# A change to a kernel

A Trainium2 kernel in raw Bass. Each change is traced through the code before it is run; then its result is given, and at the end why.

## The inputs

From the reference program:

~~~python
kernel_name = 'mk_gnn_ffn_d1_gnn_r8_9b7e7c'
~~~

The reference program's inputs, by name, type and shape:

~~~text
x: float32 [1250, 768]
src: int32 [21250]
dst: int32 [21250]
L0_gnn_W1: float32 [1024, 768]
L0_gnn_att_src1: float32 [8, 128]
L0_gnn_att_dst1: float32 [8, 128]
L0_gnn_b1: float32 [1024]
L0_gnn_W2: float32 [768, 1024]
L0_gnn_att_src2: float32 [1, 768]
L0_gnn_att_dst2: float32 [1, 768]
L0_gnn_b2: float32 [768]
L0_ffn_fc1_w: float32 [384, 768]
L0_ffn_fc1_b: float32 [384]
L0_ffn_fc2_w: float32 [768, 384]
L0_ffn_fc2_b: float32 [768]
L0_ffn_gate_pair: float32 [6, 2, 768]
L0_ffn_atom_in_w: float32 [5, 384, 768]
L0_ffn_atom_in_b: float32 [5, 384]
L0_ffn_atom_out_w: float32 [5, 768, 384]
L0_ffn_atom_out_b: float32 [5, 768]
L0_ffn_balance_bias: float32 [6, 2]
~~~

## The kernel

This version passes the check below. Parts that the changes do not touch are left out, as marked.

~~~python
from contextlib import ExitStack
import concourse.bass as bass
from concourse import mybir
F32 = mybir.dt.float32
F16 = mybir.dt.float16
I32 = mybir.dt.int32
ACT = mybir.ActivationFunctionType
ALU = mybir.AluOpType
RMAX = bass.bass_isa.ReduceOp.max
N, D = 1250, 768
H, C = 8, 128
HC = H * C
FH = 384
NE = 21250
NP = 125
NT = N // NP
NG = NT // 2
GW = 2 * NP
CE = 125
NCH = NE // CE
NS = NCH // 2
NQ = (NS + 1) // 2
RING = 4
KD, KC, KF = D // 128, HC // 128, FH // 128
HALF = D // 2
NCLS, NATOM = 6, 5
SLOPE = 0.2
EPS = 1e-16
LN_EPS = 1e-5
NORM_EPS = 1e-12
FLOOR = -1e29
BANKS3 = [(0, 500), (500, 500), (1000, 250)]
TBANK = [0, 1, 6, 7, 0]
TFREE = [0, -3, -2, -1, 1]
ATOM_SRC = [(0, 3), (0, 4), (1, 3), (1, 4), (2, 3), (2, 4)]
def ds(start, size):
    return bass.ds(start, size)
def alone(engine):
    engine.nop(nofuse=True)
def freed(engine, semaphore, value):
    if not (isinstance(value, int) and value <= 0):
        engine.wait_ge(semaphore, value)
def rounds(engine, stop, body):
    body(0)
    with engine.Fori(1, stop) as i:
        body(i)
def at(hh, k, lag):
    kk = k - lag
    return (kk // NG) % 2, kk % NG, 2 * NG * hh + kk, 2 * hh + kk // NG
def gnn_ffn_kernel(nc, x, src_cols, dst_cols, dst_rows, W1, W1T, as1T, ad1T, b1c, W2, W2T, as2T, ad2T,
                   b2, fc1T, fc1b, fc2T, fc2b, gate_pair, atom_inT, atom_inb, atom_outT, atom_outb,
                   balance, out):
    h1_d = nc.dram_tensor("h1_scratch", (N, HC), F32).ap()
    row_d = nc.dram_tensor("src_logit_rows", (H, 2, N), F32).ap()
    lc_d = nc.dram_tensor("log_count_scratch", (N, N), F32).ap()
    ctx = ExitStack()
    with ctx:
        def sb(name, shape, dt=F32, where=ctx):
            return where.enter_context(nc.sbuf_tensor(name, shape, dt))
        def sem(name):
            return ctx.enter_context(nc.semaphore(name))
        ident = sb("ident", [128, 128])
# ... lines 63 to 65 left out
        watt1 = sb("watt1", [128, KD, 2 * H])
        watt2 = sb("watt2", [128, KC, 2])
        nad1 = sb("nad1", [NP, H, NT])
# ... lines 69 to 81 left out
        atom_w = [sb(f"atom_w{i}", [128, KD * FH], F32, w_ctx) for i in range(2)]
# ... lines 83 to 91 left out
        LC = sb("LC", [NP, NT, N])
        p1 = ExitStack()
        w1_sb = sb("w1_sb", [128, KD, HC], F32, p1)
        xT = [sb(f"xT{p}", [128, KD, NP], F32, p1) for p in range(2)]
        h1st = [sb(f"h1st{p}", [NP, HC], F32, p1) for p in range(2)]
        pad1 = sb("pad1", [128, 308], F32, p1)
        xin = [sb(f"xin{p}", [NP, D], F32, p1) for p in range(2)]
        xn = [sb(f"xn{p}", [NP, D], F32, p1) for p in range(2)]
        rows1 = sb("rows1", [H, 2, N], F32, p1)
        iota16 = sb("iota16", [CE, N], F16, p1)
        srci = sb("srci", [CE, NCH], I32, p1)
        dsti = sb("dsti", [CE, NCH], I32, p1)
        srcf = sb("srcf", [CE, NCH + 2], F32, p1)
        dstf = sb("dstf", [CE, NCH + 2], F32, p1)
        dsr = sb("dsr", [NS, 2 * CE], I32, p1)
        ohs = [sb(f"ohs{a}", [CE, N], F16, p1) for a in range(RING)]
# ... lines 108 to 126 left out
        PT = [sb(f"PT{s}", [NP, NT, GW], F32, p3) for s in range(2)]
# ... lines 128 to 130 left out
        L = [sb(f"L{r}", [NP, N], F32, p3) for r in range(4)]
# ... lines 132 to 149 left out
        gp = sb("gp", [NCLS, 2, D], F32, tok_ctx)
# ... lines 151 to 163 left out
        bo = sb("bo", [NCLS, 2, D], F32, p4)
# ... lines 165 to 174 left out
        atom_b = sb("atom_b", [128, NATOM * KF], F32, p4)
# ... lines 176 to 178 left out
        bal = sb("bal", [NCLS, 2], F32, p4)
# ... lines 180 to 186 left out
        bank = [ctx.enter_context(nc.psum_tensor(f"bank{b}", [128, 512], F32)) for b in range(8)]
        consts_made = sem("consts_made")
        att_in, w1n_in, w1_in, w2n_in, w2_in = (sem(n) for n in ("att_in", "w1n_in", "w1_in", "w2n_in", "w2_in"))
        ffn_in, bias_in, edges_in = sem("ffn_in"), sem("bias_in"), sem("edges_in")
        wattp, watt_done = sem("wattp"), sem("watt_done")
        x_in = [sem(f"x_in{p}") for p in range(2)]
        stat_step, rstd_ready, xn_ready, xt_full, xT_ready = (
            sem(n) for n in ("stat_step", "rstd_ready", "xn_ready", "xt_full", "xT_ready"))
        logit_full, logit_done, h1_full, h1_out = (sem(n) for n in ("logit_full", "logit_done", "h1_full", "h1_out"))
        h1_stored = [sem(f"h1_stored{p}") for p in range(2)]
        rows_stored = sem("rows_stored")
        span_step, span_max, spans_ready = sem("span_step"), sem("span_max"), sem("spans_ready")
        oh_ready = [sem(f"oh_ready{a}") for a in range(RING)]
        oh_used = [sem(f"oh_used{a}") for a in range(RING)]
        cnt_full, ln_done, lc_done, lc_stored = (sem(n) for n in ("cnt_full", "ln_done", "lc_done", "lc_stored"))
        head_in = [sem(f"head_in{q}") for q in range(2)]
        asb_in = [sem(f"asb_in{q}") for q in range(2)]
        nadh_done, stt_done, max_done, nm_ready = (sem(n) for n in ("nadh_done", "stt_done", "max_done", "nm_ready"))
# ... lines 205 to 207 left out
        tile_ready, h2_full, h2a_done, h2b_done = (sem(n) for n in ("tile_ready", "h2_full", "h2a_done", "h2b_done"))
# ... lines 209 to 221 left out
        atom_in_sem = [sem(f"atom_in_sem{i}") for i in range(3)]
        atom_used, cls_in, hid_done = sem("atom_used"), sem("cls_in"), sem("hid_done")
# ... lines 224 to 230 left out
        def _(sp):
            def load_x(p, t):
                sp.dma_start(xin[p][:, :], x[ds(t * NP, NP), :]).then_inc(x_in[p], 16)
            def store_h1(p, i):
                sp.wait_ge(h1_out, 2 * i + (p + 1))
                sp.dma_start(h1_d[ds((2 * i + p) * NP, NP), :], h1st[p][:, :]).then_inc(h1_stored[p], 16)
            def store_lc(p, i):
                sp.wait_ge(lc_done, 2 * i + (p + 1))
                sp.dma_start(lc_d[ds((2 * i + p) * NP, NP), :], LC[:, ds(2 * i + p, 1), :]
                             .rearrange("p t n -> p (t n)")).then_inc(lc_stored, 16)
# ... lines 241 to 253 left out
            with sp.Fori(0, NG - 1) as i:
                for p in range(2):
                    sp.wait_ge(xn_ready, 2 * i + (p + 1))
                    load_x(p, 2 * i + p + 2)
                    store_lc(p, i + 1)
                    store_h1(p, i)
            sp.wait_ge(logit_done, NT)
            sp.dma_start(row_d, rows1[:, :, :]).then_inc(rows_stored, 16)
            def load_features(q, h):
                sp.dma_start(h1s[q][:, :, :], h1_d[:, ds(h * C, C)].rearrange("(s p) c -> p s c", p=NP)
                             ).then_inc(head_in[q], 16)
            def load_logits(q, h):
                row = row_d[ds(h, 1), :, :].rearrange("a b n -> a (b n)")
                sp.dma_start(asb[q][:, :, :].rearrange("p b n -> p (b n)"), row.to_broadcast([NP, 2 * N])
                             ).then_inc(asb_in[q], 16)
# ... lines 269 to 274 left out
            for p in range(2):
                sp.wait_ge(h1_stored[p], 16 * NG)
            for q in range(2):
                load_features(q, q)
# ... lines 279 to 289 left out
            sp.wait_ge(lc_stored, 16 * NT)
            def lc_load(i):
                for j in range(2):
                    if i > 0:
                        sp.wait_ge(max5, 2 * i + j - 1)
                    t = 2 * i + j
                    sp.dma_start(LCt[j][:, :], lc_d[t * NP:(t + 1) * NP, :]).then_inc(lct_in[j], 16)
            def out_store(i):
                for j in range(2):
                    first = NCLS if i == j == 0 else 0
                    t = 2 * i + j
                    sp.wait_ge(out_done[j], i + 1)
                    sp.dma_start(out[t * NP + first:(t + 1) * NP, :], ost[j][first:NP, :]
                                 ).then_inc(out_stored[j], 16)
            lc_load(0)
            sp.dma_start(fc1_sb[:, :, :], fc1T.rearrange("(k p) n -> p k n", p=128)).then_inc(ffn_in, 16)
            sp.dma_start(fc2_sb[:, :, :], fc2T.rearrange("(k p) n -> p k n", p=128)).then_inc(ffn_in, 16)
            sp.dma_start(fc2b_sb[:, :], fc2b.to_broadcast([NP, D])).then_inc(bias_in, 16)
            sp.wait_ge(h2_full, NT)
            sp.dma_start(b2_sb[:, :], b2.to_broadcast([NP, D])).then_inc(bias_in, 16)
            lc_load(1)
            lc_load(2)
            for i in range(3, NG):
                lc_load(i)
                out_store(i - 3)
            for i in range(NG - 3, NG - 1):
                out_store(i)
            sp.wait_ge(cls_done, 1)
            sp.dma_start(out[0:NCLS, :], tok_x[:, :]).then_inc(cls_stored, 16)
            out_store(NG - 1)
            for j in range(2):
                sp.wait_ge(out_stored[j], 16 * NG)
            sp.wait_ge(cls_stored, 16)
        @block.gpsimd
        def _(pool):
            pool.memset(ident[:, :], 0.0).then_inc(consts_made, 1)
            pool.wait_ge(consts_made, 1)
            pool.affine_select(out=ident[:, :], in_=ident[:, :], compare_op=ALU.not_equal, fill=1.0,
# ... lines 328 to 330 left out
            pool.iota(iota16[:, :], pattern=[[1, N]], base=0, channel_multiplier=0,
                      allow_small_or_imprecise_dtypes=True).then_inc(consts_made, 1)
            pool.iota(tlo[:, :], pattern=[[NP, NT]], base=0, channel_multiplier=0,
                      allow_small_or_imprecise_dtypes=True).then_inc(consts_made, 1)
            pool.iota(cidx[:, 0:1], pattern=[[0, 1]], base=NS, channel_multiplier=-1,
                      allow_small_or_imprecise_dtypes=True).then_inc(consts_made, 1)
            pool.iota(cidx[:, 1:2], pattern=[[0, 1]], base=1, channel_multiplier=1,
                      allow_small_or_imprecise_dtypes=True).then_inc(consts_made, 1)
            pool.memset(powers[:, 0:1], -0.5).then_inc(powers_set, 1)
            pool.memset(powers[:, 1:4], 0.5).then_inc(powers_set, 1)
            def rstd_of(p, i):
                pool.wait_ge(stat_step, 3 * (2 * i + p) + 3)
                pool.tensor_tensor(rstd[p][:, :], var[p][:, :], powers[:, 0:1], ALU.pow).then_inc(rstd_ready, 1)
# ... lines 344 to 351 left out
            def load_x5(i, j):
                t = 2 * i + j
                pool.dma_start(x5[j][:, :], x[t * NP:(t + 1) * NP, :]).then_inc(x5_in[j], 16)
# ... lines 355 to 371 left out
            for j in range(2):
                load_x5(0, j)
            pool.wait_ge(bias_in, 16 * 4)
            add_biases(0)
            pool.wait_ge(gate_step, 5)
            pool.tensor_tensor(sr[:, :], sq[:, :], powers[0:NCLS, 1:4], ALU.pow).then_inc(gate_root, 1)
            for i in range(1, NG):
                add_biases(i)
        @block.scalar
        def _(act):
            act.wait_ge(edges_in, 48)
            act.dma_start(w1n_sb[:, :, :], W1.rearrange("(h c) d -> c h d", c=C)).then_inc(w1n_in, 16)
            act.dma_start(w1_sb[:, :, :], W1T.rearrange("(k p) n -> p k n", p=128)).then_inc(w1_in, 16)
            act.dma_start(b1_sb[:, :], b1c).then_inc(bias_in, 16)
            act.dma_start(fc1b_sb[:, :], fc1b).then_inc(bias_in, 16)
            def rows_turned(p, i):
                act.wait_ge(xt_full, 2 * i + (p + 1))
                freed(act, h1_full, 2 * i + (p - 1))
                act.copy(xT[p][:, 0:4, :], bank[3][:, 0:4 * NP].rearrange("p (k n) -> p k n", k=4))
                act.copy(xT[p][:, 4:6, :], bank[4][:, 0:2 * NP].rearrange("p (k n) -> p k n", k=2)
                         ).then_inc(xT_ready, 1)
            def log_counts(p, i):
                act.wait_ge(cnt_full, 2 * i + (p + 1))
                for b, (c0, w) in enumerate(BANKS3):
                    last = act.activation(LC[:, ds(2 * i + p, 1), c0:c0 + w].rearrange("p t n -> p (t n)"),
                                          bank[b][0:NP, 0:w], ACT.Ln, bias=tiny[:, 0:1], scale=2.0)
                last.then_inc(ln_done, 1)
            def features_out(p, i):
                act.wait_ge(h1_full, 2 * i + (p + 1))
                freed(act, h1_stored[p], 16 * i)
                for half in range(2):
                    c = act.copy(h1st[p][:, half * 512:(half + 1) * 512], bank[6 + half][0:NP, :])
                c.then_inc(h1_out, 1)
            def tile_out(i):
                for p in range(2):
                    rows_turned(p, i)
                    log_counts(p, i + 1)
                    features_out(p, i)
# ... lines 410 to 415 left out
            for p in range(2):
                features_out(p, NG - 1)
            def exp(hh, k, first=False, last=False):
                if last:
                    return
                q, g, n, h = at(hh, k, 0)
                act.wait_ge(nm_ready, n + 1)
                for j in range(2):
                    r, t = (2 * k + j) % 4, 2 * g + j
                    e = act.activation(L[r][:, :], L[r][:, :], ACT.Exp, bias=nm[q][:, t:t + 1], scale=1.0,
                                       accum_out=den[q][:, t:t + 1])
                e.then_inc(exp_done, 1)
            def evac(hh, k, first=False, last=False):
                lag = 1
                if (first and k < lag) or (last and k - lag >= 2 * NG):
                    return
                q, g, n, h = at(hh, k, lag)
                for b in range(5):
                    act.wait_ge(tb_full, NG * n + b + 1)
                    if b == 0 and not (first and k - lag < 2):
                        act.wait_ge(agg_done, n + -1)
                    act.copy(PT[(k - lag) % 2][:, 2 * b:2 * b + 2, :],
                             bank[TBANK[b]][0:NP, 0:2 * GW].rearrange("p (s n) -> p s n", s=2)
                             ).then_inc(tb_evac, 1)
            def rdb_copy(hh, k, first=False, last=False):
                lag = 2
                if (first and k < lag) or (last and k - lag >= 2 * NG):
                    return
                q, g, n, h = at(hh, k, lag)
                act.wait_ge(rdb_full, n + 1)
                if not (first and k - lag < 2):
                    act.wait_ge(mul_done, n + -1)
                i = (k - lag) % 2
                act.copy(rdb[i][:, :], bank[4 + i][:, 0:GW]).then_inc(rdb_ready, 1)
            def relu(hh, k, first=False, last=False):
                lag = 4
                if (first and k < lag) or (last and k - lag >= 2 * NG):
                    return
                q, g, n, h = at(hh, k, lag)
                act.wait_ge(mul_done, n + 1)
                act.activation(hT[:, ds(h, 1), g * GW:(g + 1) * GW].rearrange("c h n -> c (h n)"),
                               tmp[(k - lag) % 2][:, :], ACT.Relu, bias=b1_sb[:, ds(h, 1)], scale=1.0
                               ).then_inc(relu_done, 1)
            def step(hh, k, **at_end):
                evac(hh, k, **at_end)
                rdb_copy(hh, k, **at_end)
                exp(hh, k, **at_end)
                relu(hh, k, **at_end)
            act.wait_ge(bias_in, 16 * 2)
            for p in range(2):
                act.wait_ge(h1_stored[p], 16 * NG)
            for k in range(2 * NG):
                step(0, k, first=True)
            with act.Fori(1, H // 2) as hh:
                for k in range(2 * NG):
                    step(hh, k)
            for k in range(2 * NG, 2 * NG + 4):
# ... lines 473 to 477 left out
            def tile_of_hT(p, i):
                freed(act, h2_full, 2 * i + (p - 1))
                act.copy(h1Tt[p][:, :, :], hT[:, :, ds((2 * i + p) * NP, NP)]).then_inc(tile_ready, 1)
            def h2_out(p, i):
                act.wait_ge(h2_full, 2 * i + (p + 1))
                act.copy(h2[:, ds(2 * i + p, 1), 0:HALF].rearrange("p t n -> p (t n)"),
                         bank[2 * p][0:NP, 0:HALF]).then_inc(h2a_done, 1)
            tile_of_hT(0, 0)
            tile_of_hT(1, 0)
            with act.Fori(0, NG - 1) as i:
                for p in range(2):
                    h2_out(p, i)
                    tile_of_hT(p, i + 1)
            atoms = [(atom_inT, a) for a in range(NATOM)] + [(atom_outT, a) for a in range(NATOM)]
            def load_atom(s):
                which, a = atoms[s]
                if s >= 3:
                    act.wait_ge(atom_used, s - 2)
                act.dma_start(atom_w[s % 3][:, :].rearrange("p (k n) -> p k n", k=KD if s < NATOM else KF),
                              which[a].rearrange("(k p) n -> p k n", p=128)).then_inc(atom_in_sem[s % 3], 16)
            def exp_5(i):
                act.wait_ge(nm5_ready, i + 1)
                for j in range(2):
                    e = act.activation(L5[j][:, :], L5[j][:, :], ACT.Exp, bias=nm5[:, j:j + 1], scale=1.0,
                                       accum_out=den5[:, j:j + 1])
                e.then_inc(exp5, 1)
            def evac_5(i, first=False):
                for b in range(5):
                    act.wait_ge(t5_full, 5 * i + b + 1)
                    if b == 0 and not first:
                        act.wait_ge(agg5, 2 * i)
                    act.copy(PT5[:, 2 * b:2 * b + 2, :],
                             bank[b % 2][0:NP, 0:2 * GW].rearrange("p (s n) -> p s n", s=2)).then_inc(t5_evac, 1)
            def ffn_5(i, tokens=False):
                for c in range(3):
                    act.wait_ge(y_full, 3 * i + c + 1)
                    act.copy(yT[:, 2 * c:2 * c + 2, :, :], bank[(c + 1) % 2][:, 0:2 * GW]
                             .rearrange("p (k j n) -> p k j n", k=2, j=2)).then_inc(y_evac, 1)
                if tokens:
                    act.wait_ge(y_evac, 3)
                    act.copy(tokT[:, :, :], yT[:, :, 0, 0:NCLS]).then_inc(tokT_done, 1)
                act.wait_ge(hid_full, i + 1)
                for m in range(KF):
                    g = act.activation(gT[:, m, :], bank[6 + m // 2][:, (m % 2) * GW:(m % 2 + 1) * GW], ACT.Gelu,
                                       bias=fc1b_sb[:, m:m + 1], scale=1.0)
                g.then_inc(gelu_done, 1)
            def hidden_of_atoms(group, atoms_from, atoms_to):
                for a in range(atoms_from, atoms_to):
                    for m in range(KF):
                        c = HALF + (a * KF + m) * 8
                        g = act.activation(hid[:, a * KF + m, :], bank[7][:, c:c + NCLS], ACT.Gelu,
                                           bias=atom_b[:, a * KF + m:a * KF + m + 1], scale=1.0)
                    g.then_inc(hid_done, 1)
            act.dma_start(atom_b[:, :], atom_inb).then_inc(cls_in, 16)
            exp_5(0)
            for p in range(2):
                h2_out(p, NG - 1)
            act.wait_ge(h2_full, NT)
            for s in range(3):
                load_atom(s)
            act.dma_start(gp[:, :, :], gate_pair).then_inc(cls_in, 16)
            act.dma_start(bal[:, :], balance).then_inc(cls_in, 16)
            for r, rows in enumerate(([r for _, r in ATOM_SRC], [l for l, _ in ATOM_SRC])):
                for n in range(0, NCLS):
                    act.dma_start(bo[n:n + 1, r, :], atom_outb[rows[n]:rows[n] + 1, :]).then_inc(cls_in, 16)
            evac_5(0, first=True)
            exp_5(1)
            evac_5(1)
            ffn_5(0, tokens=True)
            act.wait_ge(cls_in, 16 * 15)
            hidden_of_atoms(0, 0, 3)
            for s in range(3, 6):
                load_atom(s)
            exp_5(2)
            evac_5(2)
            ffn_5(1)
            hidden_of_atoms(1, 3, NATOM)
            act.wait_ge(gate_step, 12)
            act.activation(lg[2][:, :], lg[1][:, :], ACT.Exp).then_inc(gate_exp, 1)
            for s in range(6, 8):
                load_atom(s)
            exp_5(3)
            evac_5(3)
            ffn_5(2)
            exp_5(4)
            evac_5(4)
            for s in range(8, 10):
                load_atom(s)
            ffn_5(3)
            ffn_5(4)
        @block.tensor
        def _(pe):
            def clear(begin):
                for b, (c0, w) in enumerate(BANKS3):
                    mm = pe.matmul(bank[b][0:NP, 0:w], zeros16[:, 0:NP], iota16[:, c0:c0 + w],
                                   start=begin, stop=not begin, skip_group_check=True)
                return mm
            def count_edges(p, i):
                count = pe.value_load(spans[0:1, ds(2 * i + (NT + p), 1)], min_val=1, max_val=NQ)
                before = pe.value_load(spans[0:1, ds(2 * i + (2 * NT + p), 1)], min_val=0, max_val=NQ * NT)
                freed(pe, ln_done, 2 * i + p)
                clear(True)
                with pe.Fori(0, count) as c:
                    for a in range(RING):
                        pe.wait_ge(oh_ready[a], before + c + 1)
                        for b, (c0, w) in enumerate(BANKS3):
                            mm = pe.matmul(bank[b][0:NP, 0:w], ohd[a][:, :], ohs[a][:, c0:c0 + w],
                                           start=False, stop=False, skip_group_check=True)
                        mm.then_inc(oh_used[a], 1)
                clear(False).then_inc(cnt_full, 1)
            pe.wait_ge(consts_made, 5)
            pe.wait_ge(spans_ready, 1)
# ... lines 590 to 600 left out
            def turn(p, i):
                pe.wait_ge(xn_ready, 2 * i + (p + 1))
                freed(pe, xT_ready, 2 * i + p)
                for k in range(KD):
                    b, c = (3, k) if k < 4 else (4, k - 4)
                    mm = pe.transpose(bank[b][:, c * NP:(c + 1) * NP], xn[p][:, k * 128:(k + 1) * 128],
                                      ident[0:NP, 0:NP])
                mm.then_inc(xt_full, 1)
            def logit_products(p, i):
                pe.wait_ge(xT_ready, 2 * i + (p + 1))
                freed(pe, logit_done, 2 * i + p)
                for k in range(KD):
                    pe.matmul(bank[5][0:H, 0:NP], watt1[:, k, 0:H], xT[p][:, k, :],
                              start=(k == 0), stop=(k == KD - 1))
                for k in range(KD):
                    mm = pe.matmul(bank[5][0:NP, 128:128 + H], xT[p][:, k, :], watt1[:, k, H:2 * H],
                                   start=(k == 0), stop=(k == KD - 1))
                mm.then_inc(logit_full, 1)
            def products(p, i):
                freed(pe, h1_out, 2 * i + p)
                for half in range(2):
                    for k in range(KD):
                        mm = pe.matmul(bank[6 + half][0:NP, :], xT[p][:, k, :],
                                       w1_sb[:, k, half * 512:(half + 1) * 512],
                                       start=(k == 0), stop=(k == KD - 1))
                mm.then_inc(h1_full, 1)
            def tile_products(i):
                for p in range(2):
                    turn(p, i)
                    count_edges(p, i + 1)
                    logit_products(p, i)
                    products(p, i)
            rounds(pe, NG - 1, tile_products)
            pe.wait_ge(w2n_in, 16)
            pe.wait_ge(ln_done, NT)
            for c in range(KC):
                for k in range(KD):
                    mm = pe.matmul(bank[0][:, 2 * c:2 * c + 2], w2n_sb[:, k, c * 128:(c + 1) * 128],
                                   att2[:, :, k], start=(k == 0), stop=(k == KD - 1))
            mm.then_inc(wattp, 1)
            for p in range(2):
                turn(p, NG - 1)
                logit_products(p, NG - 1)
            for p in range(2):
                products(p, NG - 1)
            def turn_bank(hh, k, b, first=False, last=False):
                lag = 1
                if (first and k < lag) or (last and k - lag >= 2 * NG):
                    return
                q, g, n, h = at(hh, k, lag)
                if b == 0:
                    pe.wait_ge(exp_done, n + 1)
                if not (first and k == lag and b < 4):
                    pe.wait_ge(tb_evac, NG * n + TFREE[b])
                for s in range(2):
                    for j in range(2):
                        mm = pe.transpose(bank[TBANK[b]][0:NP, (2 * s + j) * NP:(2 * s + j + 1) * NP],
                                          L[(2 * (k - lag) + j) % 4][:, (2 * b + s) * NP:(2 * b + s + 1) * NP],
                                          ident[0:NP, 0:NP])
                mm.then_inc(tb_full, 1)
            def aggregate(hh, k, b, first=False, last=False):
                lag = 2
                if (first and k < lag) or (last and k - lag >= 2 * NG):
# ... lines 664 to 674 left out
                if b == 4:
                    mm.then_inc(agg_done, 1)
            def spread(hh, k, first=False, last=False):
                lag = 2
                if (first and k < lag) or (last and k - lag >= 2 * NG):
# ... lines 680 to 690 left out
            def step(hh, k, **at_end):
                for b in range(4):
                    turn_bank(hh, k, b, **at_end)
                spread(hh, k, **at_end)
                aggregate(hh, k, 0, **at_end)
                turn_bank(hh, k, 4, **at_end)
                for b in range(1, 5):
                    aggregate(hh, k, b, **at_end)
            pe.wait_ge(watt_done, 3)
            pe.wait_ge(h1_out, NT)
            for k in range(2 * NG):
                step(0, k, first=True)
# ... lines 703 to 711 left out
            def second_features(p, i):
                pe.wait_ge(tile_ready, 2 * i + (p + 1))
                freed(pe, h2a_done, 2 * i + (p - 1))
                freed(pe, h2b_done, 2 * i + (p - 1))
                for b, (c0, w) in enumerate(((0, HALF), (HALF, HALF + 2))):
                    for k in range(KC):
                        mm = pe.matmul(bank[2 * p + b][0:NP, 0:w], h1Tt[p][:, k, :], w2_sb[:, k, c0:c0 + w],
                                       start=(k == 0), stop=(k == KC - 1))
                mm.then_inc(h2_full, 1)
            def spread_logits(p, i):
                pe.wait_ge(h2b_done, 2 * i + (p + 1))
                freed(pe, row_out, 2 * i + (p - 1))
                pe.matmul(bank[4 + p][0:NP, 0:NP], as2c[p][:, 0:1].to_broadcast([NP, NP]), ident[0:NP, 0:NP],
                          start=True, stop=True).then_inc(row_full, 1)
# ... lines 726 to 757 left out
            def aggregate_5(i, j):
                if j == 0:
                    pe.wait_ge(t5_evac, 5 * i + 5)
                freed(pe, x2_done[j], i)
                for b in range(2):
                    for s in range(NT):
                        mm = pe.matmul(bank[2 + 2 * j + b][0:NP, 0:HALF], PT5[:, s, j * NP:(j + 1) * NP],
                                       h2[:, s, b * HALF:(b + 1) * HALF], start=(s == 0), stop=(s == NT - 1))
                mm.then_inc(agg5, 1)
# ... lines 767 to 800 left out
            def ffn_down(i, j):
                if j == 0:
                    pe.wait_ge(gelu_done, i + 1)
                    if i < 2:
                        pe.wait_ge(hid_done, (3, NATOM)[i])
                else:
                    pe.wait_ge(out_done[0], i + 1)
                for b in range(2):
                    for m in range(KF):
                        mm = pe.matmul(bank[6 + b][0:NP, 0:HALF], gT[:, m, j * NP:(j + 1) * NP],
                                       fc2_sb[:, m, b * HALF:(b + 1) * HALF], start=(m == 0), stop=(m == KF - 1))
                mm.then_inc(ffn_full, 1)
# ... lines 813 to 848 left out
        def _(dve):
# ... lines 850 to 853 left out
            dve.wait_ge(consts_made, 8)
            dve.tensor_scalar(a1[:, :], tlo[:, :], cmax[:, 0:1], None, ALU.is_le).then_inc(span_step, 1)
            dve.tensor_scalar(a2[:, :], tlo[:, :], float(NP - 1), cmin[:, 0:1], ALU.add, ALU.is_ge
                              ).then_inc(span_step, 1)
            dve.wait_ge(span_step, 4)
            dve.tensor_tensor(a3[:, :], a1[:, :], a2[:, :], ALU.mult).then_inc(span_step, 1)
            dve.wait_ge(span_step, 5)
            dve.tensor_scalar(vv[:, 0:NT], a3[:, :], cidx[:, 0:1], None, ALU.mult).then_inc(span_step, 1)
            dve.tensor_scalar(vv[:, NT:2 * NT], a3[:, :], cidx[:, 1:2], None, ALU.mult).then_inc(span_step, 1)
            dve.memset(srcf[:, NCH:NCH + 2], -1.0)
            dve.memset(dstf[:, NCH:NCH + 2], -1.0)
# ... lines 865 to 868 left out
            dve.wait_ge(span_max, 1)
            dve.tensor_scalar(sp0[:, 0:NT], vr[0:1, 0:NT], -1.0, float(NS), ALU.mult, ALU.add).then_inc(span_step, 1)
            dve.wait_ge(span_step, 9)
            dve.tensor_scalar(sp0[:, 0:NT], sp0[:, 0:NT], float(NS - 1), None, ALU.min).then_inc(span_step, 1)
            dve.wait_ge(span_step, 10)
            dve.tensor_tensor(hi0[:, :], vr[0:1, NT:2 * NT], sp0[:, 0:NT], ALU.subtract).then_inc(span_step, 1)
            dve.wait_ge(span_step, 11)
            dve.tensor_scalar(hi0[:, :], hi0[:, :], 1.0, 0.5, ALU.max, ALU.mult).then_inc(span_step, 1)
            dve.wait_ge(span_step, 12)
            dve.tensor_scalar(hi0[:, :], hi0[:, :], 0.25, None, ALU.add).then_inc(span_step, 1)
            dve.wait_ge(span_step, 13)
            dve.tensor_scalar(hi0[:, :], hi0[:, :], 2.0 ** 23, None, ALU.add).then_inc(span_step, 1)
            dve.wait_ge(span_step, 14)
            dve.tensor_scalar(sp0[:, NT:2 * NT], hi0[:, :], -2.0 ** 23, None, ALU.add).then_inc(span_step, 1)
            dve.memset(sp0[:, 2 * NT:2 * NT + 1], 0.0).then_inc(span_step, 1)
            for t in range(1, NT):
# ... lines 885 to 889 left out
            def one_hots(p, i):
                start = dve.value_load(spans[0:1, ds(2 * i + p, 1)], min_val=0, max_val=NS - 1)
                count = dve.value_load(spans[0:1, ds(2 * i + (NT + p), 1)], min_val=1, max_val=NQ)
                before = dve.value_load(spans[0:1, ds(2 * i + (2 * NT + p), 1)], min_val=0, max_val=NQ * NT)
                with dve.Fori(0, count) as c:
                    pair = (start + 2 * c).with_bounds(min_val=0, max_val=NS - 1)
                    for a in range(RING):
                        dve.wait_ge(oh_used[a], before + c + 1)
                        dve.tensor_scalar(ohs[a][:, :], iota16[:, :], srcf[:, ds(2 * pair + a, 1)], None,
                                          ALU.is_equal)
                        dve.tensor_scalar(ohd[a][:, :], iota16[:, ds((2 * i + p) * NP, NP)],
                                          dstf[:, ds(2 * pair + a, 1)], None, ALU.is_equal
                                          ).then_inc(oh_ready[a], 1)
            def mend(p, i):
                dve.wait_ge(ln_done, 2 * i + (p + 1))
                v = LC[:, ds(2 * i + p, 1), :].rearrange("p t n -> p (t n)")
                dve.scalar_tensor_tensor(v, v, 1e30, v, ALU.mult, ALU.min).then_inc(lc_done, 1)
            def statistics(p, i):
                t = 2 * i + p
                dve.wait_ge(x_in[p], 16 * (i + 1))
                for b in range(2):
                    s = dve.bn_stats(stats[p][:, b, :], xin[p][:, b * HALF:(b + 1) * HALF])
                s.then_inc(stat_step, 1)
                dve.wait_ge(stat_step, 3 * t + 1)
                alone(dve)
                dve.bn_aggr(mv[p][:, :], stats[p][:, :, :]).then_inc(stat_step, 1)
                dve.wait_ge(stat_step, 3 * t + 2)
                dve.tensor_scalar(var[p][:, :], mv[p][:, 1:2], LN_EPS, None, ALU.add).then_inc(stat_step, 1)
            def normalise(p, i):
                t = 2 * i + p
                dve.wait_ge(rstd_ready, t + 1)
                freed(dve, xt_full, t - 1)
                dve.tensor_scalar(xn[p][:, :], xin[p][:, :], mv[p][:, 0:1], rstd[p][:, 0:1],
                                  ALU.subtract, ALU.mult).then_inc(xn_ready, 1)
            def logits_out(p, i):
                t = 2 * i + p
                dve.wait_ge(logit_full, t + 1)
                dve.tensor_copy(rows1[:, 0, ds(t * NP, NP)], bank[5][0:H, 0:NP])
                dve.tensor_scalar(rows1[:, 1, ds(t * NP, NP)], bank[5][0:H, 0:NP], SLOPE, None, ALU.mult)
                dve.tensor_scalar(nad1[:, :, ds(t, 1)].rearrange("p h t -> p (h t)"), bank[5][0:NP, 128:128 + H],
                                  SLOPE - 1.0, None, ALU.mult).then_inc(logit_done, 1)
            dve.wait_ge(spans_ready, 1)
            for p in range(2):
                one_hots(p, 0)
            statistics(0, 0)
            normalise(0, 0)
            for p in range(2):
# ... lines 937 to 940 left out
            def features(i):
                for p in range(2):
                    one_hots(p, i + 1)
                    statistics(1 - p, i + p)
                    normalise(1 - p, i + p)
                    mend(p, i + 1)
                    logits_out(p, i)
# ... lines 948 to 951 left out
            both = bank[0][:, 0:2 * KC].rearrange("p (k c) -> p k c", k=KC)
            dve.tensor_copy(watt2[:, :, :], both).then_inc(watt_done, 1)
            dve.tensor_copy(w2_sb[:, :, D:D + 2], both).then_inc(watt_done, 1)
            for p in range(2):
                logits_out(p, NG - 1)
            dve.wait_ge(lc_done, NT)
            dve.wait_ge(rows_stored, 16)
            def logits(hh, k, first=False, last=False):
                if last:
                    return
                q, g, n, h = at(hh, k, 0)
                if g == 0:
                    dve.wait_ge(asb_in[q], 16 * (hh + 1))
                    dve.tensor_copy(nadh[q][:, :], nad1[:, ds(h, 1), :].rearrange("p h t -> p (h t)")
                                    ).then_inc(nadh_done, 1)
                    dve.wait_ge(nadh_done, h + 1)
                for j in range(2):
                    r, t = (2 * k + j) % 4, 2 * g + j
                    if not (first and k < 2):
                        dve.wait_ge(tb_full, NG * n + -NG)
                    dve.scalar_tensor_tensor(L[r][:, :], asb[q][:, 1, :], nadh[q][:, t:t + 1], asb[q][:, 0, :],
                                             ALU.add, ALU.max).then_inc(stt_done, 1)
                for j in range(2):
                    r, t = (2 * k + j) % 4, 2 * g + j
                    dve.wait_ge(stt_done, 2 * n + (j + 1))
                    alone(dve)
                    dve.tensor_tensor_reduce(out=L[r][:, :], in0=L[r][:, :], in1=LC[:, t, :], scale=1.0,
                                             scalar=-3e38, op0=ALU.add, op1=ALU.max,
                                             accum_out=mx[q][:, t:t + 1]).then_inc(max_done, 1)
                dve.wait_ge(max_done, 2 * n + 2)
                dve.tensor_scalar(nm[q][:, 2 * g:2 * g + 2], mx[q][:, 2 * g:2 * g + 2], FLOOR, -1.0,
                                  ALU.max, ALU.mult).then_inc(nm_ready, 1)
            def reciprocals(hh, k, first=False, last=False):
                lag = 1
                if (first and k < lag) or (last and k - lag >= 2 * NG):
                    return
                q, g, n, h = at(hh, k, lag)
                dve.wait_ge(exp_done, n + 1)
                dve.tensor_scalar(dn[q][:, 2 * g:2 * g + 2], den[q][:, 2 * g:2 * g + 2], EPS, None, ALU.add
                                  ).then_inc(dn_done, 1)
                dve.wait_ge(dn_done, n + 1)
                dve.reciprocal(rden[q][:, 2 * g:2 * g + 2], dn[q][:, 2 * g:2 * g + 2]).then_inc(rden_ready, 1)
            def multiply(hh, k, first=False, last=False):
                lag = 3
                if (first and k < lag) or (last and k - lag >= 2 * NG):
                    return
                q, g, n, h = at(hh, k, lag)
                dve.wait_ge(agg_done, n + 1)
                dve.wait_ge(rdb_ready, n + 1)
                if not (first and k - lag < 2):
                    dve.wait_ge(relu_done, n + -1)
                i = (k - lag) % 2
                dve.tensor_tensor(tmp[i][:, :], bank[2 + i][:, 0:GW], rdb[i][:, :], ALU.mult).then_inc(mul_done, 1)
            def step(hh, k, **at_end):
                logits(hh, k, **at_end)
                reciprocals(hh, k, **at_end)
                multiply(hh, k, **at_end)
# ... lines 1009 to 1016 left out
            def h2_out(p, i):
                t = 2 * i + p
                dve.wait_ge(h2_full, t + 1)
                last = bank[2 * p + 1]
                dve.tensor_copy(as2c[p][:, :], last[0:NP, HALF:HALF + 1])
                dve.tensor_scalar(nad2[:, ds(t, 1)], last[0:NP, HALF + 1:HALF + 2], SLOPE - 1.0, None, ALU.mult)
                dve.tensor_copy(h2[:, ds(t, 1), HALF:D].rearrange("p t n -> p (t n)"), last[0:NP, 0:HALF]
                                ).then_inc(h2b_done, 1)
            def row_of(source, t, start, width):
                dve.wait_ge(row_full, t + 1)
                dve.tensor_copy(asb2[:, 0, ds(start, width)], source[0:NP, 0:width])
                dve.tensor_scalar(asb2[:, 1, ds(start, width)], source[0:NP, 0:width], SLOPE, None, ALU.mult
                                  ).then_inc(row_out, 1)
            def tile_row(p, i):
                row_of(bank[4 + p], 2 * i + p, (2 * i + p) * NP, NP)
# ... lines 1032 to 1041 left out
            def reciprocals_5(i):
                dve.wait_ge(exp5, i + 1)
                dve.tensor_scalar(dn5[:, :], den5[:, :], EPS, None, ALU.add).then_inc(dn5_done, 1)
                dve.wait_ge(dn5_done, i + 1)
                dve.reciprocal(rden5[:, :], dn5[:, :]).then_inc(rden5_done, 1)
# ... lines 1047 to 1088 left out
            def out_5(i, j, first=False):
                dve.wait_ge(ffn_full, 2 * i + (j + 1))
                dve.wait_ge(x2f_done[j], i + 1)
                if not first:
                    dve.wait_ge(out_stored[j], 16 * i)
                for b in range(2):
                    c = slice(b * HALF, (b + 1) * HALF)
                    s = dve.tensor_tensor(ost[j][:, c], bank[6 + b][0:NP, 0:HALF], x2f[j][:, c], ALU.add)
                s.then_inc(out_done[j], 1)
            steps = [0]
            def link(ins):
                steps[0] += 1
                ins.then_inc(gate_step, 1)
                dve.wait_ge(gate_step, steps[0])
            def save_tokens():
                dve.wait_ge(y_ready, 1)
                dve.tensor_copy(tok_y[:, :], y5[0][0:NCLS, :])
                dve.tensor_copy(tok_x[:, :], x2[0][0:NCLS, :]).then_inc(tok_saved, 1)
# ... lines 1107 to 1123 left out
            def gate_weights():
                dve.wait_ge(gate_exp, 1)
                link(dve.tensor_reduce(g1[1][:, :], lg[2][:, :], mybir.AxisListType.X, ALU.add))
                link(dve.reciprocal(g1[2][:, :], g1[1][:, :]))
                link(dve.tensor_scalar(lg[3][:, :], lg[2][:, :], g1[2][:, 0:1], None, ALU.mult))
                link(dve.tensor_tensor(g1[3][:, :], lg[3][:, 1:2], lg[3][:, 0:1], ALU.is_gt))
                link(dve.tensor_scalar(g1[4][:, :], g1[3][:, :], -1.0, 1.0, ALU.mult, ALU.add))
                link(dve.tensor_tensor(g1[5][:, :], g1[3][:, :], lg[3][:, 1:2], ALU.mult))
                link(dve.tensor_tensor(g1[0][:, :], g1[4][:, :], lg[3][:, 0:1], ALU.mult))
            def pick_hidden():
                dve.wait_ge(pick_zero, 1)
                dve.wait_ge(hid_done, NATOM)
                for n, (l, r) in enumerate(ATOM_SRC):
                    for a_from, a_to in ((l, r), (r, l)):
                        dve.tensor_copy(pick[:, a_to, :, n], hid[:, a_from * KF:(a_from + 1) * KF, n]
                                        ).then_inc(pick_done, 1)
            def add_route(r, used, weight):
                dve.wait_ge(atom_used, used)
                for b in range(2):
                    c = slice(b * HALF, (b + 1) * HALF)
                    s = dve.tensor_tensor(cw[:, r, c], bank[6 + b][0:NCLS, 0:HALF], bo[:, r, c], ALU.add)
                s.then_inc(cand_read, 1)
                dve.wait_ge(cand_read, 2 - r)
                return dve.scalar_tensor_tensor(tok_x[:, :], cw[:, r, :], weight[:, 0:1], tok_x[:, :],
                                                ALU.mult, ALU.add)
# ... lines 1149 to 1184 left out
def kernel(**inputs):
# ... lines 1186 to 1218 left out
    for name, value in fed.items():
        value = np.ascontiguousarray(value)
        arrays[f"in_{name}"] = value
        args.append(nc.dram_tensor(f"in_{name}", value.shape, mybir.dt.from_np(value.dtype), kind="ExternalInput").ap())
    out = nc.dram_tensor("out_0", (N, D), F32, kind="ExternalOutput").ap()
# ... lines 1224 to 1227 left out
~~~

## The check

Each version is built for the chip and then run in the instruction-level simulator with its race detector on. The run must end, and the outputs must be finite and agree with the reference within bounds. A version can fail by a data race, a semaphore race, a deadlock, NaN or inf, wrong values, a read of memory that it has not written, or a refusal by the build. The simulator fills memory that was never written with NaN and refuses most reads of bytes that still belong to an earlier tile.

## Change 1, to the kernel above

~~~diff
--- before.py
+++ after.py
@@ -98,6 +98,7 @@
         xin = [sb(f"xin{p}", [NP, D], F32, p1) for p in range(2)]
         xn = [sb(f"xn{p}", [NP, D], F32, p1) for p in range(2)]
         rows1 = sb("rows1", [H, 2, N], F32, p1)
+        tile_rows = [sb(f"tile_rows{p}", [2 * H, NP], F32, p1) for p in range(2)]
         iota16 = sb("iota16", [CE, N], F16, p1)
         srci = sb("srci", [CE, NCH], I32, p1)
         dsti = sb("dsti", [CE, NCH], I32, p1)
@@ -192,7 +193,8 @@
         x_in = [sem(f"x_in{p}") for p in range(2)]
         stat_step, rstd_ready, xn_ready, xt_full, xT_ready = (
             sem(n) for n in ("stat_step", "rstd_ready", "xn_ready", "xt_full", "xT_ready"))
-        logit_full, logit_done, h1_full, h1_out = (sem(n) for n in ("logit_full", "logit_done", "h1_full", "h1_out"))
+        logit_full, logit_rows, column_full, logit_done, h1_full, h1_out = (
+            sem(n) for n in ("logit_full", "logit_rows", "column_full", "logit_done", "h1_full", "h1_out"))
         h1_stored = [sem(f"h1_stored{p}") for p in range(2)]
         rows_stored = sem("rows_stored")
         span_step, span_max, spans_ready = sem("span_step"), sem("span_max"), sem("spans_ready")
@@ -257,7 +259,7 @@
                     load_x(p, 2 * i + p + 2)
                     store_lc(p, i + 1)
                     store_h1(p, i)
-            sp.wait_ge(logit_done, NT)
+            sp.wait_ge(logit_rows, NT)
             sp.dma_start(row_d, rows1[:, :, :]).then_inc(rows_stored, 16)
             def load_features(q, h):
                 sp.dma_start(h1s[q][:, :, :], h1_d[:, ds(h * C, C)].rearrange("(s p) c -> p s c", p=NP)
@@ -301,19 +303,41 @@
                     sp.wait_ge(out_done[j], i + 1)
                     sp.dma_start(out[t * NP + first:(t + 1) * NP, :], ost[j][first:NP, :]
                                  ).then_inc(out_stored[j], 16)
+            atoms = [(atom_inT, a) for a in range(NATOM)] + [(atom_outT, a) for a in range(NATOM)]
+            def load_atom(s):
+                which, a = atoms[s]
+                if s >= 3:
+                    sp.wait_ge(atom_used, s - 2)
+                sp.dma_start(atom_w[s % 3][:, :].rearrange("p (k n) -> p k n", k=KD if s < NATOM else KF),
+                             which[a].rearrange("(k p) n -> p k n", p=128)).then_inc(atom_in_sem[s % 3], 16)
             lc_load(0)
+            sp.dma_start(atom_b[:, :], atom_inb).then_inc(cls_in, 16)
             sp.dma_start(fc1_sb[:, :, :], fc1T.rearrange("(k p) n -> p k n", p=128)).then_inc(ffn_in, 16)
             sp.dma_start(fc2_sb[:, :, :], fc2T.rearrange("(k p) n -> p k n", p=128)).then_inc(ffn_in, 16)
             sp.dma_start(fc2b_sb[:, :], fc2b.to_broadcast([NP, D])).then_inc(bias_in, 16)
+            lc_load(1)
             sp.wait_ge(h2_full, NT)
             sp.dma_start(b2_sb[:, :], b2.to_broadcast([NP, D])).then_inc(bias_in, 16)
-            lc_load(1)
+            for s in range(3):
+                load_atom(s)
+            sp.dma_start(gp[:, :, :], gate_pair).then_inc(cls_in, 16)
+            sp.dma_start(bal[:, :], balance).then_inc(cls_in, 16)
+            for r, rows in enumerate(([r for _, r in ATOM_SRC], [l for l, _ in ATOM_SRC])):
+                for n in range(0, NCLS):
+                    sp.dma_start(bo[n:n + 1, r, :], atom_outb[rows[n]:rows[n] + 1, :]).then_inc(cls_in, 16)
             lc_load(2)
-            for i in range(3, NG):
-                lc_load(i)
-                out_store(i - 3)
-            for i in range(NG - 3, NG - 1):
-                out_store(i)
+            for s in range(3, 6):
+                load_atom(s)
+            lc_load(3)
+            out_store(0)
+            for s in range(6, 8):
+                load_atom(s)
+            lc_load(4)
+            out_store(1)
+            for s in range(8, 10):
+                load_atom(s)
+            out_store(2)
+            out_store(3)
             sp.wait_ge(cls_done, 1)
             sp.dma_start(out[0:NCLS, :], tok_x[:, :]).then_inc(cls_stored, 16)
             out_store(NG - 1)
@@ -452,6 +476,10 @@
                 if (first and k < lag) or (last and k - lag >= 2 * NG):
                     return
                 q, g, n, h = at(hh, k, lag)
+                if first and k == lag:
+                    act.wait_ge(bias_in, 16 * 2)
+                    for p in range(2):
+                        act.wait_ge(h1_stored[p], 16 * NG)
                 act.wait_ge(mul_done, n + 1)
                 act.activation(hT[:, ds(h, 1), g * GW:(g + 1) * GW].rearrange("c h n -> c (h n)"),
                                tmp[(k - lag) % 2][:, :], ACT.Relu, bias=b1_sb[:, ds(h, 1)], scale=1.0
@@ -461,9 +489,6 @@
                 rdb_copy(hh, k, **at_end)
                 exp(hh, k, **at_end)
                 relu(hh, k, **at_end)
-            act.wait_ge(bias_in, 16 * 2)
-            for p in range(2):
-                act.wait_ge(h1_stored[p], 16 * NG)
             for k in range(2 * NG):
                 step(0, k, first=True)
             with act.Fori(1, H // 2) as hh:
@@ -488,13 +513,6 @@
                 for p in range(2):
                     h2_out(p, i)
                     tile_of_hT(p, i + 1)
-            atoms = [(atom_inT, a) for a in range(NATOM)] + [(atom_outT, a) for a in range(NATOM)]
-            def load_atom(s):
-                which, a = atoms[s]
-                if s >= 3:
-                    act.wait_ge(atom_used, s - 2)
-                act.dma_start(atom_w[s % 3][:, :].rearrange("p (k n) -> p k n", k=KD if s < NATOM else KF),
-                              which[a].rearrange("(k p) n -> p k n", p=128)).then_inc(atom_in_sem[s % 3], 16)
             def exp_5(i):
                 act.wait_ge(nm5_ready, i + 1)
                 for j in range(2):
@@ -528,41 +546,26 @@
                         g = act.activation(hid[:, a * KF + m, :], bank[7][:, c:c + NCLS], ACT.Gelu,
                                            bias=atom_b[:, a * KF + m:a * KF + m + 1], scale=1.0)
                     g.then_inc(hid_done, 1)
-            act.dma_start(atom_b[:, :], atom_inb).then_inc(cls_in, 16)
             exp_5(0)
             for p in range(2):
                 h2_out(p, NG - 1)
-            act.wait_ge(h2_full, NT)
-            for s in range(3):
-                load_atom(s)
-            act.dma_start(gp[:, :, :], gate_pair).then_inc(cls_in, 16)
-            act.dma_start(bal[:, :], balance).then_inc(cls_in, 16)
-            for r, rows in enumerate(([r for _, r in ATOM_SRC], [l for l, _ in ATOM_SRC])):
-                for n in range(0, NCLS):
-                    act.dma_start(bo[n:n + 1, r, :], atom_outb[rows[n]:rows[n] + 1, :]).then_inc(cls_in, 16)
             evac_5(0, first=True)
             exp_5(1)
             evac_5(1)
             ffn_5(0, tokens=True)
             act.wait_ge(cls_in, 16 * 15)
             hidden_of_atoms(0, 0, 3)
-            for s in range(3, 6):
-                load_atom(s)
             exp_5(2)
             evac_5(2)
             ffn_5(1)
             hidden_of_atoms(1, 3, NATOM)
             act.wait_ge(gate_step, 12)
             act.activation(lg[2][:, :], lg[1][:, :], ACT.Exp).then_inc(gate_exp, 1)
-            for s in range(6, 8):
-                load_atom(s)
             exp_5(3)
             evac_5(3)
             ffn_5(2)
             exp_5(4)
             evac_5(4)
-            for s in range(8, 10):
-                load_atom(s)
             ffn_5(3)
             ffn_5(4)
         @block.tensor
@@ -610,26 +613,30 @@
                 pe.wait_ge(xT_ready, 2 * i + (p + 1))
                 freed(pe, logit_done, 2 * i + p)
                 for k in range(KD):
-                    pe.matmul(bank[5][0:H, 0:NP], watt1[:, k, 0:H], xT[p][:, k, :],
-                              start=(k == 0), stop=(k == KD - 1))
-                for k in range(KD):
-                    mm = pe.matmul(bank[5][0:NP, 128:128 + H], xT[p][:, k, :], watt1[:, k, H:2 * H],
+                    mm = pe.matmul(bank[5][0:2 * H, 0:NP], watt1[:, k, :], xT[p][:, k, :],
                                    start=(k == 0), stop=(k == KD - 1))
                 mm.then_inc(logit_full, 1)
-            def products(p, i):
+            def logit_columns(p, i):
+                pe.wait_ge(logit_rows, 2 * i + (p + 1))
+                alone(pe)
+                pe.transpose(bank[5][0:NP, 128:128 + 2 * H], tile_rows[p][:, :], ident[0:2 * H, 0:2 * H]
+                             ).then_inc(column_full, 1)
+            def products(p, i, columns):
                 freed(pe, h1_out, 2 * i + p)
                 for half in range(2):
                     for k in range(KD):
                         mm = pe.matmul(bank[6 + half][0:NP, :], xT[p][:, k, :],
                                        w1_sb[:, k, half * 512:(half + 1) * 512],
                                        start=(k == 0), stop=(k == KD - 1))
+                    if half == 0 and columns is not None:
+                        logit_columns(columns, i)
                 mm.then_inc(h1_full, 1)
             def tile_products(i):
                 for p in range(2):
                     turn(p, i)
                     count_edges(p, i + 1)
                     logit_products(p, i)
-                    products(p, i)
+                    products(p, i, columns=p)
             rounds(pe, NG - 1, tile_products)
             pe.wait_ge(w2n_in, 16)
             pe.wait_ge(ln_done, NT)
@@ -640,9 +647,11 @@
             mm.then_inc(wattp, 1)
             for p in range(2):
                 turn(p, NG - 1)
+                if p == 1:
+                    logit_columns(0, NG - 1)
                 logit_products(p, NG - 1)
-            for p in range(2):
-                products(p, NG - 1)
+            products(0, NG - 1, columns=1)
+            products(1, NG - 1, columns=None)
             def turn_bank(hh, k, b, first=False, last=False):
                 lag = 1
                 if (first and k < lag) or (last and k - lag >= 2 * NG):
@@ -924,10 +933,14 @@
             def logits_out(p, i):
                 t = 2 * i + p
                 dve.wait_ge(logit_full, t + 1)
+                dve.tensor_copy(tile_rows[p][:, :], bank[5][0:2 * H, 0:NP])
                 dve.tensor_copy(rows1[:, 0, ds(t * NP, NP)], bank[5][0:H, 0:NP])
-                dve.tensor_scalar(rows1[:, 1, ds(t * NP, NP)], bank[5][0:H, 0:NP], SLOPE, None, ALU.mult)
-                dve.tensor_scalar(nad1[:, :, ds(t, 1)].rearrange("p h t -> p (h t)"), bank[5][0:NP, 128:128 + H],
-                                  SLOPE - 1.0, None, ALU.mult).then_inc(logit_done, 1)
+                dve.tensor_scalar(rows1[:, 1, ds(t * NP, NP)], bank[5][0:H, 0:NP], SLOPE, None, ALU.mult
+                                  ).then_inc(logit_rows, 1)
+                dve.wait_ge(column_full, t + 1)
+                dve.tensor_scalar(nad1[:, :, ds(t, 1)].rearrange("p h t -> p (h t)"),
+                                  bank[5][0:NP, 128 + H:128 + 2 * H], SLOPE - 1.0, None, ALU.mult
+                                  ).then_inc(logit_done, 1)
             dve.wait_ge(spans_ready, 1)
             for p in range(2):
                 one_hots(p, 0)
@@ -955,6 +968,7 @@
             for p in range(2):
                 logits_out(p, NG - 1)
             dve.wait_ge(lc_done, NT)
+            dve.wait_ge(logit_done, NT)
             dve.wait_ge(rows_stored, 16)
             def logits(hh, k, first=False, last=False):
                 if last:
~~~

### Trace

**Step 1, inventory.**
- p1: `tile_rows[0..1]`, [16, 125] F32, between `rows1` and `iota16`.
- Semaphores `logit_rows` and `column_full` are new.
- SP: the `row_d` store waits on `logit_rows`. The atom, gate, balance and bias loads move here from ACT, and `lc_load(1)` moves ahead of the `h2_full` wait.
- ACT: the `bias_in` and `h1_stored` waits move to the first `relu`. The loads are removed, with one `h2_full` wait.
- PE: one 16-row logit product into `bank[5]`, then a transpose into columns 128..143, placed inside `products` or in the tail.
- DVE: `logits_out` gets one more copy and a wait on `column_full`; a `logit_done` wait precedes the heads.

**Step 2, is the arithmetic the same?** `watt1[:, k, :]` is [128, 16] and `xT[p][:, k, :]` is [128, 125], so the output is [16, 125]. Rows 0..7 are the source logits and rows 8..15 the destination logits. The transpose takes [16, 125] with identity [16, 16] and gives [125, 16]. Destination heads land in columns 128+8..128+15, exactly `bank[5][0:NP, 128 + H:128 + 2 * H]`. All is F32, PE reads SBUF and DVE reads PSUM, so the operands are legal. The largest column is 143, inside one bank. The values agree.

**Step 3, do the banks collide?** The transpose waits on `logit_rows >= 2i+p+1`, incremented by the last of three DVE reads of `bank[5]` on an in-order queue. DVE then waits on `column_full >= t+1` before it reads the columns, and the next `logit_products` waits on `logit_done >= 2i+p`. The row group has ended before the transpose, so cleared written-bits cost nothing, as the Trainium skill's PSUM page explains for banks with no open group. In `products` the transpose targets bank 5, while the groups are in banks 6 and 7. `mm` is not reassigned by it, so `h1_full` still rides on the last product.

**Step 4, can `tile_rows` be overwritten early by its own writer?** Tile t+2 reuses slot p. DVE has already passed `column_full >= t+1`, so the PE read of tile t is complete. DVE writes it before `logit_rows`, hence before the first read.

**Step 5, does the steady loop hang?** For i=0, p=0, PE issues turn 0, counts tile 2, raises `logit_full` to 1, runs half 0, then waits for `logit_rows` 1. DVE reaches `logits_out(0, 0)` after `one_hots(0, 1)`, statistics for tile 1, and `mend(0, 1)`. That mend needs `ln_done` 3, from ACT `log_counts(0, 1)`, which precedes `features_out(0, 0)` and needs no `h1_full` of this tile. DVE therefore arrives, PE transposes and both move on.

For i=2, p=1, statistics take tile 6. SP loads it after `store_h1(1, 1)`, needing `h1_out` 4, from products already past their own transpose. `normalise` of tile 6 needs `xt_full` 5, already raised by turn 4. PE has turned tile 5 with `xn_ready` 6. No cycle appears. At i=3, the last trip, the same relations hold with 7 and 8.

**Step 6, the tail.** PE runs turn 8 and logit 8, turn 9, `logit_columns(0, 4)` (needs `logit_rows` 9), logit 9 (needs `logit_done` 9), half 0 of product 8, then `logit_columns(1, 4)` (needs 10). DVE performs `logits_out(0, 4)` and then `logits_out(1, 4)`. Turn 9 needs `xn_ready` 10, whose DVE lines are left out; the passing PE tail also had it before any product. DVE needs `column_full` 9 before raising `logit_done` 9, and PE issues that transpose first. The tail finishes.

**Step 7, rows and `nad1`.** `rows1` is complete when `logit_rows` reaches 10, so the earlier store is covered. `nad1` is read on DVE after `dve.wait_ge(logit_done, NT)`.

**Step 8, is the moved `h1_stored` wait still early enough?** Bytes ahead of `xin` in p1: 24576 + 6000 + 8192 + 1232 = 40000. `hT` is indexed [128, 8, 1250] F32, also 40000 bytes, which suggests that it overlays `w1_sb`, `xT` and `h1st`. Its only writer is `relu`, and the wait now precedes its first call, k=4 with `first=True`. ACT `evac` follows `tb_full`, from PE work issued after the products and after `h1_out` 10. It would be exposed only if `PT` lay over `h1st`; the declaration lines between are left out. `bias_in` 32 also still precedes the first use of `b1_sb`.

**Step 9, is the relocated p1 tail exposed to the p3 buffers?** `tile_rows` begins at about p1 offset 40000 + 12288 + 10000 = 62288 and ends at about 63288. The last read is `logit_columns(1, 4)`. DVE writers of p3 now wait for `logit_done` 10, which follows it. `h1s` loads wait on all `h1_stored`, whose last follows `h1_full` 10, after the transpose. The `asb` loads are the open case: `rows_stored` now follows only `logit_rows`, so it does not cover that PE read. Whether `asb` covers these bytes, and which waits precede its first load, is in lines left out. This remains a risk, not a finding. The p1 growth is about 1000 bytes.

**Step 10, SP order in the last phase.** `lc_load(1)` waits for `max5` 1 and 2, the first two logit tiles; these need `lc_load(0)`, and the b2 bias feeds the Pool's `add_biases` instead. Then `h2_full` 10, b2 and atoms 0..2 follow. `lc_load(2)` needs `max5` 4. Atoms 3..5 need `atom_used` 3, which the old ACT order met before `exp_5(2)`, hence without `lc_load(3)`.

Atoms 6 and 7 need `atom_used` 5, formerly met before `exp_5(3)` and `ffn_5(2)`, so neither `lc_load(4)` nor `out_store(1)` is needed. Atoms 8 and 9 need 7, formerly met before `ffn_5(3)`. `out_5(3)` is what waits for `out_store(2)`, and it comes later. In reverse, `out_store(0)` ahead of atom 6 and `out_store(1)` ahead of atom 8 need only gelu 0 and 1, which ACT produced before those loads. No cycle.

**Step 11, counts and destinations.** `cls_in` still receives 1 + 2 + 12 = 15 increments of 16, matching `16 * 15`. Atom slots keep their per-slot semaphore and `atom_used` guard. `gp`, `bal`, `bo` and the first atoms remain behind `h2_full` NT. `atom_b` now follows `lc_load(0)` rather than ACT's feature loop; what its 60 bytes overlay is left out. The removed ACT `h2_full` wait is repeated by `h2_out(1, 4)`, which waits for 10.

**Step 12, weighing.** No printed line yields a certain fault. The riskiest new access is the PE read of `tile_rows[1]` in the tail: `dve.wait_ge(logit_done, NT)` closes it against DVE, while only an unseen overlay with `asb` could reopen it as a race. The forecast is a pass, with a race as the main alternative.

Verdict before the run: it passes the check (chance of passing: 66 in 100).

### Result

The version passed the check.

## Why change 1 passed

A near version failed with a data race:

~~~text
RaceCondition: Single-core race (core 0)
READ(nad1) without proper synchronization with prior op WRITE(nad1) which is DVE instruction #536, but this READ is only synchronized with DVE instructions through #535.
Prior Instruction I-4752 : DVE TensorScalarPtr wait:S[column_full]>=10 out=[dt.float32@nad1_set+9:[[80, 125], [10, 8]]] in=[dt.float32@bank5_set+136:[[512, 125], [1, 8]], -0.8] op0=AluOpType.mult reverse0=False op1=AluOpType.bypass reverse1=False apply_transpose=False is_tensor_scalar_addr=False is_scalar_tensor_tensor=False is_tensor_tensor_scan=False negate_second_output=False  update:S[logit_done]++1
[cut]
~~~

From that version to this one:

~~~diff
--- before.py
+++ after.py
@@ -622,5 +622,5 @@
                 pe.transpose(bank[5][0:NP, 128:128 + 2 * H], tile_rows[p][:, :], ident[0:2 * H, 0:2 * H]
                              ).then_inc(column_full, 1)
-            def products(p, i, columns=True):
+            def products(p, i, columns):
                 freed(pe, h1_out, 2 * i + p)
                 for half in range(2):
@@ -629,6 +629,6 @@
                                        w1_sb[:, k, half * 512:(half + 1) * 512],
                                        start=(k == 0), stop=(k == KD - 1))
-                    if half == 0 and columns:
-                        logit_columns(p, i)
+                    if half == 0 and columns is not None:
+                        logit_columns(columns, i)
                 mm.then_inc(h1_full, 1)
             def tile_products(i):
@@ -637,5 +637,5 @@
                     count_edges(p, i + 1)
                     logit_products(p, i)
-                    products(p, i)
+                    products(p, i, columns=p)
             rounds(pe, NG - 1, tile_products)
             pe.wait_ge(w2n_in, 16)
@@ -651,6 +651,6 @@
                     logit_columns(0, NG - 1)
                 logit_products(p, NG - 1)
-            products(0, NG - 1, columns=False)
-            products(1, NG - 1)
+            products(0, NG - 1, columns=1)
+            products(1, NG - 1, columns=None)
             def turn_bank(hh, k, b, first=False, last=False):
                 lag = 1
@@ -969,4 +969,5 @@
                 logits_out(p, NG - 1)
             dve.wait_ge(lc_done, NT)
+            dve.wait_ge(logit_done, NT)
             dve.wait_ge(rows_stored, 16)
             def logits(hh, k, first=False, last=False):
~~~

The weakest place is tile 9's column of `nad1`. In the original kernel SP waited `sp.wait_ge(logit_done, NT)` before storing `row_d`, and DVE waited `rows_stored`. That chain also covered the `nad1` write, which raises `logit_done`. The change makes SP wait for `logit_rows`, raised before the `nad1` write, so `rows_stored` no longer implies it. The line that restores the order is `dve.wait_ge(logit_done, NT)`, before the `nadh` copies read `nad1`.

The near version lacked that line. Its message names the write at `nad1_set+9`, waiting `column_full` >= 10 and updating `logit_done`, as DVE #536, while the read is synchronized only through #535. The reader is not printed; it is likely `dve.tensor_copy(nadh[q]...)`.

The other differences place the last transpose in product 8 instead of product 9. They order no `nad1` access. Each line set alone: not run.

The rule comes from the message: the checker does not take DVE queue order as ordering a read after a write. The Trainium skill's VectorE page agrees that a same-engine read-after-write can be stale without a semaphore. Inside `logits_out`, the transpose is kept in order by `logit_rows`, `column_full` and `logit_done`.

On a chip. No chip run of this version is shown, and a pass in the simulator leaves that open.

The trace in hindsight. The forecast was right. Step 7 decided it by quoting the wait; step 9 noticed that `rows_stored` now follows only `logit_rows`, but applied this to `asb`, not `nad1`, and step 12 ranked `tile_rows[1]` as riskiest.
Step 8 is false in "exposed only if `PT` lay over `h1st`": ACT also writes `L`, `den` and `rdb` before the moved wait.
Step 10 is false in "need only gelu 0 and 1": `ffn_down` also waits `hid_done` 3 and 5, and `out_5` waits `x2f_done`.
Steps 6, 8, 9 and 11 leaned on left-out lines. The pass settles, for the simulator, the `asb` overlay, the moved `h1_stored` wait and the `atom_b` placement.

To carry over. When a semaphore that a DMA waits on is split into an earlier and a later one, list every buffer the old chain through that DMA's completion also ordered, including reads on the engine that wrote them, and find a wait for each.
